# A change to a kernel

A Trainium2 kernel in raw Bass. Each change is traced through the code before it is run; then its result is given, and at the end why.

## The inputs

From the reference program:

~~~python
kernel_name = 'mk_xattn_ffn_d4_seqx_r8_6072d8'
~~~

The reference program's inputs, by name, type and shape:

~~~text
x: float32 [4, 512, 128]
ctx_1024: float32 [4, 32, 128]
mask_B_ik0: int32 [4]
mask_Bx1xSxS2_bk1: bool [4, 1, 512, 32]
L0_xattn_Wq: float32 [128, 512]
L0_xattn_Wk: float32 [128, 512]
L0_xattn_Wv: float32 [128, 512]
L0_xattn_Wo: float32 [512, 128]
L0_xattn_bo: float32 [128]
L0_ffn_gate_w: float32 [8, 128]
L0_ffn_gate_b: float32 [8]
L0_ffn_expert_bias: float32 [8]
L0_ffn_w1: float32 [8, 128, 512]
L0_ffn_b1: float32 [8, 512]
L0_ffn_w2: float32 [8, 512, 128]
L0_ffn_b2: float32 [8, 128]
L1_xattn_Wq: float32 [128, 128]
L1_xattn_Wk: float32 [128, 128]
L1_xattn_Wv: float32 [128, 128]
L1_xattn_Wo: float32 [128, 128]
L1_ffn_gate: float32 [128, 16]
L1_ffn_W1: float32 [16, 128, 256]
L1_ffn_b1: float32 [16, 256]
L1_ffn_W2: float32 [16, 256, 128]
L1_ffn_b2: float32 [16, 128]
L2_xattn_Wq: float32 [128, 128]
L2_xattn_bq: float32 [128]
L2_xattn_Wk: float32 [128, 128]
L2_xattn_bk: float32 [128]
L2_xattn_Wv: float32 [128, 128]
L2_xattn_bv: float32 [128]
L2_xattn_Wo: float32 [128, 128]
L2_xattn_bo: float32 [128]
L2_ffn_fast_b: float32 [16, 16]
L2_ffn_w_fc: float32 [512, 128]
L2_ffn_w_proj: float32 [128, 512]
L2_ffn_u: float32 [512, 16]
L2_ffn_v: float32 [16, 128]
L2_ffn_gate: float32 []
L3_xattn_Wq: float32 [128, 128]
L3_xattn_Wk: float32 [128, 128]
L3_xattn_Wv: float32 [128, 128]
L3_xattn_Wo: float32 [128, 128]
L3_ffn_signatures_raw: float32 [64, 128]
L3_ffn_knot_values: float32 [8]
L3_ffn_temperature: float32 [1]
L3_ffn_compress_w1: float32 [128, 32]
L3_ffn_compress_b1: float32 [32]
L3_ffn_compress_w2: float32 [32, 2]
L3_ffn_compress_b2: float32 [2]
L3_ffn_spline_w1: float32 [64, 2, 16]
L3_ffn_spline_b1: float32 [64, 16]
L3_ffn_spline_w2: float32 [64, 16, 1]
L3_ffn_spline_b2: float32 [64, 1]
L3_ffn_directions: float32 [64, 128]
L3_ffn_norm_gamma: float32 [128]
L3_ffn_norm_beta: float32 [128]
L3_ffn_output_scale: float32 [1]
~~~

## The kernel

This version passes the check below. Parts that the changes do not touch are left out, as marked.

~~~python
from contextlib import ExitStack
import concourse.bass as bass
from concourse import mybir
F32 = mybir.dt.float32
F32R = mybir.dt.float32r
U8 = mybir.dt.uint8
I32 = mybir.dt.int32
ALU = mybir.AluOpType
ACT = mybir.ActivationFunctionType
AX_X = mybir.AxisListType.X
P = 128
B, S, D = 4, 512, 128
W = S // P
SK = 32
H0, DH0, KW = 8, 64, 8
H, DH = 16, 8
# ... lines 17 to 20 left out
MOE = {1: (8, 4), 3: (16, 2)}
# ... lines 22 to 30 left out
SLOT_TILES = {l: T * TOPK[l] + MOE[l][0] - 1 for l in MOE}
# ... lines 32 to 37 left out
EARLY = {1: 4, 3: 12}
# ... lines 39 to 51 left out
def build(nc, A, out):
    ctx = ExitStack()
    with ctx:
# ... lines 55 to 61 left out
        bank = [ctx.enter_context(nc.psum_tensor(f"bank{i}", [P, 512], F32)) for i in range(8)]
        xT_ps, s_ps, e_ps, o_ps, y_ps = bank[0], bank[2:4], bank[4:6], [bank[6], bank[1]], bank[7]
# ... lines 64 to 66 left out
        mask16 = sb("mask16", H)
# ... lines 68 to 103 left out
        aB = {2: sb("aB2", B * 512), 4: VW0, 6: sb("aB6", B * 512)}
# ... lines 105 to 109 left out
        mx = sb("mx", 2 * H)
# ... lines 111 to 113 left out
        rs = sb("rs", 2 * H)
        on = sb("on", S)
        oT = sb("oT", S)
        xnT_all = sb("xnT_all", B * S)
# ... lines 118 to 189 left out
        sc7 = aB[4][:, 0:T * (NT + COMP)]
# ... lines 191 to 229 left out
        s_aB = sem("s_aB")
# ... lines 231 to 236 left out
        s_s = sem("s_s")
# ... lines 238 to 272 left out
        s_gat = [sem(f"s_gat{i}") for i in range(max(UNDER_WAY.values()))]
        s_yp = [sem(f"s_yp{r}") for r in range(PLACES)]
        s_scat = [sem(f"s_scat{b}") for b in range(B)]
        s_xs = [sem(f"s_xs{r}") for r in range(PLACES)]
        s_xt = sem("s_xt")
        s_xc = sem("s_xc")
        s_wc = sem("s_wc")
        s_hh = sem("s_hh")
        s_hr = sem("s_hr")
        s_my = sem("s_my")
        s_yb = sem("s_yb")
        s_ys = [sem(f"s_ys{r}") for r in range(PLACES)]
        s_gad = sem("s_gad")
        s_sum = sem("s_sum")
        s_h5, s_r5, s_q5 = sem("s_h5"), sem("s_r5"), sem("s_q5")
        s_sc, s_h7, s_hg7, s_cb7, s_th7 = (sem(n) for n in (
            "s_sc", "s_h7", "s_hg7", "s_cb7", "s_th7"))
        s_sg, s_ex, s_oh, s_ohP, s_ohT, s_tb, s_par, s_pw7, s_o7, s_op7 = (sem(n) for n in (
            "s_sg", "s_ex", "s_oh", "s_ohP", "s_ohT", "s_tb", "s_par", "s_pw7", "s_o7", "s_op7"))
        s_xb = sem("s_xb")
        s_ev = sem("s_ev")
        s_n7 = sem("s_n7")
        s_out = sem("s_out")
        def tile_of(buf, i, n=P):
            return buf[:, i * n:(i + 1) * n]
        def kept_of(l, b):
# ... lines 299 to 304 stand in the diff
            return bank[6][:, 0:(W + 1) * MOE[1][0]] if l == 1 else bank[0][:, 128:128 + (W + 1) * MOE[3][0]]
        def list_no(l):
            return 0 if l == 1 else 2
        def early_bank(l):
            return bank[7] if l == 1 else bank[3]
        def own_store(s):
            return s in SHARE
        def known_at(l, s):
            k = EARLY[l] + s - FROM[l]
            return (k,) if EARLY[l] <= k < SLOT_TILES[l] else ()
        def stored(l, s):
            u = s % PLACES
            if l == 3 and own_store(s):
                return s_yp[u], 16 * own_stores(u, s)
            return s_ys[u], 16 * (placed_by(l, u, s + 1) - (own_stores(u, s) if l == 3 else 0))
        def own_stores(u, s):
            return sum(own_store(k) for k in range(u, s + 1, PLACES))
        def placed_by(l, u, s):
            done = {1: 0, 3: len(range(u, SLOT_TILES[1], PLACES))}[l]
            return done + len(range(u, s, PLACES))
        res_before = {0: 0, 2: 4, 4: 8, 5: 12, 6: 16}
        att_before = {2: 0, 4: 4, 6: 8}
        moe_before = {1: 0, 3: 4}
        tile_before = {1: 0, 3: SLOT_TILES[1]}
        def placed(n):
            return s_scat[n % PLACED], 16 * (W + n // PLACED + 1)
# ... lines 331 to 511 left out
        def _(pool):
# ... lines 513 to 599 left out
            for b in range(B):
                nc.gpsimd.tensor_tensor(kB2[:, b * 512:(b + 1) * 512].rearrange("p (h j) -> p h j", h=H),
                                        kT[:, b * SK:(b + 1) * SK].unsqueeze(1).to_broadcast([P, H, SK]),
                                        mask16[:, :].unsqueeze(2).to_broadcast([P, H, SK]), ALU.mult).then_inc(s_kB, 1)
# ... lines 604 to 647 left out
            def subtract(t):
# ... lines 649 to 652 left out
                nc.gpsimd.tensor_tensor(tile_of(e_sb, t % 2, 512).rearrange("p (h j) -> p h j", h=H),
                                        tile_of(s_sb, t % 2, 512).rearrange("p (h j) -> p h j", h=H),
                                        mx[:, (t % 2) * H:(t % 2 + 1) * H].unsqueeze(2).to_broadcast([P, H, SK]), ALU.subtract).then_inc(s_sub, 1)
# ... lines 656 to 710 left out
        def _(dve):
# ... lines 712 to 740 left out
            def masked_keys(l):
                dve.wait_ge(s_kT, AL.index(l) + 1)
# ... lines 743 to 746 left out
            def masked_values(l):
                dve.wait_ge(s_v, AL.index(l) + 1)
                vb = vB[l][:, :].rearrange("p (t c) -> p t c", c=VC)
                v.tensor_tensor(vb[:, :, 0:HC * DH].rearrange("p t (h d) -> p t h d", h=HC),
                                bank[VALUES[l]][:, :].rearrange("p (t h d) -> p t h d", h=HC, d=DH),
                                mask4[:, :].unsqueeze(1).unsqueeze(3).to_broadcast([P, B * 4, HC, DH]), ALU.mult)
                if l == 4:
                    v.tensor_tensor(bo4[:, :], bo4[:, :], bank[2][:, 256:256 + D], ALU.add)
                v.tensor_copy(vb[:, :, HC * DH:VC], mask4[:, :].unsqueeze(1).to_broadcast([P, B * 4, HC])).then_inc(s_vB, 1)
# ... lines 756 to 773 left out
            def prepare5(stage):
                if stage == 0:
                    dve.wait_ge(s_c5, loads["s_c5"])
                    scale_of(wfc, 0, 4)
                elif stage == 1:
                    ternary(wfc, 0, 4)
                elif stage == 2:
                    dve.wait_ge(s_p5, 1)
                    v.tensor_copy(wfcT[:, :], bank[0][:, :])
                    scale_of(wpj, 0, 1)
                elif stage == 3:
                    ternary(wpj, 0, 1)
                elif stage == 4:
                    dve.wait_ge(s_p5, 2)
                    v.tensor_copy(wpjT[:, :], bank[1][:, :]).then_inc(s_v5, 1)
                    dve.wait_ge(s_p5, 3)
                    v.tensor_copy(t1[:, :], bank[0][0:16, 0:P]).then_inc(s_v5, 1)
                else:
                    dve.wait_ge(s_p5, 4)
                    v.scalar_tensor_tensor(wfcT[:, :], bank[1][:, :], gate5[:, 0:1], wfcT[:, :], ALU.mult, ALU.add).then_inc(s_v5, 1)
            def prepare7(stage):
                if stage == 1:
                    prepare7_clusters()
                    return
                dve.wait_ge(s_c7, loads["s_c7"])
                v.tensor_scalar(sgq[:, 0:NT], raw[:, :], 0.3, None, ALU.is_gt)
                v.tensor_scalar(sgq[:, NT:2 * NT], raw[:, :], -0.3, None, ALU.is_lt)
                dve.drain()
                v.tensor_tensor(sgq[:, 0:NT], sgq[:, 0:NT], sgq[:, NT:2 * NT], ALU.subtract)
                dve.drain()
                v.tensor_tensor(sgq[:, 0:NT], sgq[:, 0:NT], raw[:, :], ALU.subtract)
                dve.drain()
                sigs = rhs7[:, CL:CL + NT]
                v.tensor_tensor(sigs, raw[:, :], sgq[:, 0:NT], ALU.add)
                dve.drain()
# ... lines 809 to 827 left out
            def w_scores(b):
                s = s_ps[b % 2][:, 0:256].rearrange("p (g j) -> p g j", j=KW)
# ... lines 830 to 858 left out
            def gating(l, b):
                E = MOE[l][0]
                w_ = [P, W, E]
                def tiles(buf):
                    return buf[:, 0:W * E].rearrange("p (w e) -> p w e", w=W)
                if l == 1:
                    dve.wait_ge(s_g, b + 1)
                    dve.wait_ge(s_rstd, norm_no(1, b) + 1)
                    if b == 0:
                        dve.wait_ge(s_c0, loads["s_c0"])
                        dve.wait_ge(s_bo8, 2)
                    v.tensor_tensor(tiles(gv), tiles(bank[1]), of_norm(rstd, 1, b).unsqueeze(2).to_broadcast(w_), ALU.mult).then_inc(s_gr, 1)
                    dve.drain()
                    v.tensor_tensor(tiles(gv), tiles(gv), gbe[:, :].unsqueeze(1).to_broadcast(w_), ALU.add)
                    dve.drain()
                    first_largest(tiles(gsel), tiles(gv), E, W).then_inc(s_sel, 1)
                    return
                dve.wait_ge(s_g, B + b + 1)
                for w in range(W):
                    t = b * W + w
                    v.max(tile_of(top, t, 8), xT_ps[:, w * E:(w + 1) * E])
                dve.drain()
                for w in range(W):
                    t = b * W + w
                    v.max_index(tile_of(top_i, w, 8), tile_of(top, t, 8), xT_ps[:, w * E:(w + 1) * E])
                dve.drain()
                v.tensor_copy(top_f[:, :], top_i[:, :])
                dve.drain()
                ranked = top_f[:, :].rearrange("p (w k) -> p k w", w=W)[:, 0:3]
                chosen = choice[:, :].rearrange("p (k w e) -> p k w e", k=3, w=W)
                each = [P, 3, W, E]
                v.tensor_tensor(chosen, iota[:, :].unsqueeze(1).unsqueeze(1).to_broadcast(each), ranked.unsqueeze(3).to_broadcast(each), ALU.is_equal)
                dve.drain()
                v.tensor_reduce(gsel[:, 0:W * E], choice[:, :].rearrange("p (k n) -> p n k", k=3), AX_X, ALU.add).then_inc(s_sel, 1)
            def route(l, b):
                E = MOE[l][0]
                K, n = TOPK[l], W * E
                dve.wait_ge(s_rank, (b + 1) if l == 1 else B + b + 1)
                placed = ranks_at(l)
                picks = gsel if l == 1 else choice
                v.tensor_tensor(slot_at[:, 0:n].rearrange("p (w e) -> p w e", w=W), placed[:, 0:n].rearrange("p (w e) -> p w e", w=W),
                                kept_of(l, b - 1).unsqueeze(1).to_broadcast([P, W, E]), ALU.add)
                v.tensor_tensor(kept_of(l, b), kept_of(l, b - 1), placed[:, n:n + E], ALU.add).then_inc(s_rk, 1)
                dve.drain()
                if l == 1 and b == 3:
                    v.tensor_scalar(zero_at[0:1, :], kept_of(l, 3)[0:1, :], 1.0, None, ALU.add).then_inc(s_za, 1)
                v.tensor_tensor(slot_k[:, 0:K * n].rearrange("p (k n) -> p k n", k=K), picks[:, 0:K * n].rearrange("p (k n) -> p k n", k=K),
                                slot_at[:, 0:n].unsqueeze(1).to_broadcast([P, K, n]), ALU.mult)
                dve.drain()
                v.tensor_reduce(slot_f[:, 0:K * W], slot_k[:, 0:K * n].rearrange("p (t e) -> p t e", e=E), AX_X, ALU.add)
                dve.drain()
                v.tensor_copy(slots[:, :].rearrange("p (k t) -> p k t", k=3)[:, 0:K, b * W:(b + 1) * W],
                              slot_f[:, 0:K * W].rearrange("p (k w) -> p k w", k=K)).then_inc(s_slot, 1)
            def early_list(l, stage):
                E, M, NS, Z = MOE[l][0], EARLY[l], SLOT_TILES[l], SLOT_TILES[3]
# ... lines 914 to 935 left out
                else:
                    dve.wait_ge(s_lr, no + 1)
                    v.tensor_scalar(filled[0:E, Z - NS:Z], at[0:E, 320:320 + NS], float(P), None, ALU.mult)
                    v.tensor_copy(at_list[l][:, 0:M], at[0:1, 256:256 + M])
                    v.tensor_copy(es_late[l][:, LAG:LAG + M], at[0:1, 272:272 + M]).then_inc(s_es, 1)
            def tile_list(l, stage):
                E, NS, Q, M = MOE[l][0], SLOT_TILES[l], segs[l], EARLY[l]
                no, Z = list_no(l), SLOT_TILES[3]
                if stage == 0:
                    n = B * NS
# ... lines 946 to 948 left out
                    v.scalar_tensor_tensor(filled[0:E, Z:Z + n].rearrange("p (b n) -> p b n", b=B), rounded[0:E, 0:n].rearrange("p (b n) -> p b n", b=B), ROUND,
                                           filled[0:E, Z - NS:Z].unsqueeze(1).to_broadcast([E, B, NS]), ALU.subtract, ALU.max)
                    dve.drain()
                    v.tensor_tensor(lens[0:E, 0:n], filled[0:E, Z:Z + n], filled[0:E, Z - NS:Z - NS + n], ALU.subtract).then_inc(s_ln, 1)
                elif stage == 1:
                    found = list_bank(l)[0:NS, 256:256 + 3 * Q + 2]
                    dve.wait_ge(s_le, no + 2)
                    v.tensor_scalar(reach[l][0:NS, 1:Q + 1], found[:, 0:Q], number[0:NS, 0:1], None, ALU.is_le)
                    dve.drain()
                    v.tensor_tensor(one_seg[0:NS, 0:Q + 1], reach[l][0:NS, 0:Q + 1], reach[l][0:NS, 1:Q + 2], ALU.subtract)
                    dve.drain()
                    both = picked[0:NS, 0:2 * (Q + 1)].rearrange("p (i q) -> p i q", i=2)
                    v.tensor_tensor(both, one_seg[0:NS, 0:Q + 1].unsqueeze(1).to_broadcast([NS, 2, Q + 1]),
                                    found[:, Q:3 * Q + 2].rearrange("p (i q) -> p i q", i=2), ALU.mult)
                    dve.drain()
                    v.tensor_reduce(of_f[0:NS, 0:2], both, AX_X, ALU.add).then_inc(s_lo, 1)
                else:
                    dve.wait_ge(s_lr, no + 2)
                    v.tensor_copy(at_list[l][:, M:NS], list_bank(l)[0:1, M:NS])
                    v.tensor_copy(es_late[l][:, LAG + M:LAG + NS], list_bank(l)[0:1, 64 + M:64 + NS]).then_inc(s_es, 1)
# ... lines 969 to 1016 left out
            masked_values(2)
# ... lines 1018 to 1031 left out
            w_scores(1)
            fold_bias(0)
            w_probs(0)
            w_scores(2)
            fold_bias(1)
            w_probs(1)
            add_w(0)
            w_scores(3)
            fold_bias(2)
            w_probs(2)
            add_w(1)
            gating(1, 0)
            fold_bias(3)
            w_probs(3)
            add_w(2)
            route(1, 0)
            gating(1, 1)
            add_w(3)
            route(1, 1)
            gating(1, 2)
            route(1, 2)
            early_list(1, 0)
            gating(1, 3)
            early_list(1, 1)
            early_list(1, 2)
            route(1, 3)
# ... lines 1058 to 1064 stand in the diff
                    v.tensor_tensor(s[0:SK], s[0:SK], cap4[0:SK, :].unsqueeze(1).to_broadcast([SK, H, SK]), ALU.min)
                    dve.drain()
                if l == 6:
                    if t >= 2:
                        dve.wait_ge(s_sub, g - 1)
                    kept = tile_of(s_sb, t % 2, 512).rearrange("p (h j) -> p h j", h=H)
                    v.tensor_tensor(kept, s, cap6[:, t * SK:(t + 1) * SK].unsqueeze(1).to_broadcast([P, H, SK]), ALU.min).then_inc(s_cs, 1)
                    dve.drain()
                    v.tensor_reduce(m, kept, AX_X, ALU.max).then_inc(s_mx, 1)
                    return
                v.tensor_reduce(m, s, AX_X, ALU.max)
                dve.drain()
                if t >= 2:
                    dve.wait_ge(s_e, g - 1)
                v.tensor_tensor(tile_of(e_sb, t % 2, 512).rearrange("p (h j) -> p h j", h=H), s,
                                m.unsqueeze(2).to_broadcast([P, H, SK]), ALU.subtract).then_inc(s_sub, 1)
            def normalise(l, p):
                g = att_before[l] * W + 2 * p
                o = o_ps[p % 2][:, 0:8 * VC].rearrange("p (c v) -> p c v", c=8)
                r = rs[:, :].rearrange("p (c h) -> p c h", c=8)
                dve.wait_ge(s_o, g + 2)
                v.reciprocal(r, o[:, :, HC * DH:VC])
                dve.drain()
                if p % 2 == 0 and p:
                    dve.wait_ge(s_oP, att_before[l] + p // 2)
                v.tensor_tensor(tile_of(on, p % 2, 2 * P).rearrange("p (c h d) -> p c h d", c=8, h=HC),
                                o[:, :, 0:HC * DH].rearrange("p c (h d) -> p c h d", h=HC),
                                r.unsqueeze(3).to_broadcast([P, 8, HC, DH]), ALU.mult).then_inc(s_on, 1)
            def period(l, t):
                if 0 <= t + 1 < T:
                    max_sub(l, t + 1)
# ... lines 1096 to 1127 left out
            def moe(l):
# ... lines 1129 to 1131 left out
                    if s >= PLACES:
                        dve.wait_ge(*stored(l, s - PLACES))
                    dve.wait_ge(s_my, s + (tb + 1))
                    v.tensor_tensor(tile_of(ys, s % PLACES), bank[6 + s % 2][:, 0:P], b2all[:, bass.ds(e * P, P)], ALU.add).then_inc(s_yb, 1)
                def weight(s, e):
                    if s >= RING:
                        dve.wait_ge(s_hh, s + (tb + 1 - RING))
                    v.tensor_copy(w1s[l][s % RING], wall[:, bass.ds(e * n, n)]).then_inc(s_wc, 1)
                NS = SLOT_TILES[l]
                if l == 1:
                    dve.wait_ge(s_wall, 32)
                    dve.wait_ge(s_b2l, 16)
                else:
                    dve.wait_ge(s_wall, 64)
                    dve.wait_ge(s_b2l, 32)
                dve.wait_ge(s_es, list_no(l) + 1)
                experts = dict(enumerate(v_loads(es_late[l][0:1, LAG:LAG + EARLY[l]], E)))
                for s in range(NS):
                    experts.pop(s - LAG - 1, None)
                    if s == FROM[l]:
                        dve.wait_ge(s_es, list_no(l) + 2)
                    for k in known_at(l, s):
                        experts[k] = v_loads(es_late[l][0:1, k + LAG:k + LAG + 1], E)[0]
                    weight(s, experts[s])
                    if s >= LAG:
                        add_bias(s - LAG, experts[s - LAG])
                    if s % 2:
                        dve.drain()
                    beside(l, s)
                    if l == 3 and s in (NS - 4, NS - 2):
# ... lines 1162 to 1167 stand in the diff
            def v_loads(src, E):
                _, values = nc.values_load_multi_w_load_instructions(src, engines=(mybir.EngineType.DVE,), min_val=0, max_val=E - 1,
                                                                        skip_runtime_bounds_check_because="a minimum on the chip bounds them")
                return values
            def beside(l, s):
# ... lines 1173 to 1183 stand in the diff
                    if s == 7:
                        masked_values(6)
                    if s == 12:
                        dve.wait_ge(s_set, 11)
                        v.copy_predicated(cap6[:, :], mask_u8[:, :], neg3[:, :])
                    if s in (10, 18):
                        gate_weights((s - 10) // 8)
                    if s in (50, 52, 54):
                        add_experts(3, 0, ((s - 50) // 2,))
                    if s == 56:
                        stats_of(norm_no(4, 0), 0)
            moe(1)
# ... lines 1196 to 1218 stand in the diff
            masked_keys(4)
# ... lines 1220 to 1228 stand in the diff
                for c in range(4):
                    r = tile_of(r5, c % 2, S)
                    dve.wait_ge(s_r5, b * 4 + (c + 1))
                    v.tensor_tensor(tile_of(h_sb, (b % 2) * 4 + c, S), r, r, ALU.mult).then_inc(s_q5, 1)
            for t in range(-1, 18):
                period(4, t)
            squares(0)
            squares(1)
            period(4, 20)
            for b in range(2):
                add_y(5, b)
                stats_of(24 + b, b)
                squares(b + 2)
            add_y(5, 2)
            stats_of(26, 2)
            add_y(5, 3)
            def c7_(i):
                return c7[:, i * T * 8:(i + 1) * T * 8]
            def per_tile(i):
                return c7_(i).rearrange("p (w n) -> p w n", w=T)
            n_sc = CL + NT + COMP
            half = T // 2
            def tiles_of(hf):
                return slice(hf * half, (hf + 1) * half)
            def of_half(i, hf):
                return c7_(i)[:, hf * half * 8:(hf + 1) * half * 8]
# ... lines 1255 to 1383 left out
        def _(act):
# ... lines 1385 to 1390 left out
            def all_of(b):
                return tile_of(xnT_all, b, S)
# ... lines 1393 to 1417 left out
            def turned(l, b):
                n = norm_no(l, b)
                act.wait_ge(s_xT, n + 1)
                if l == 4:
                    a.activation(all_of(b), xT_ps[:, :], ACT.Identity, bias=ones[:, 0:1]).then_inc(s_xnT, 1)
                else:
                    a.copy(all_of(b), xT_ps[:, :]).then_inc(s_xnT, 1)
# ... lines 1425 to 1439 left out
            def period(l, t):
                if l == 6 and t == 4:
                    turned(6, 3)
                if t >= 11 and t % W == 3 and t < 11 + T:
                    turned(l + 1, (t - 11) // W)
                if 0 <= t < T:
                    copy(l, t)
                if l == 4 and t - 1 in LATE:
                    turned(4, LATE.index(t - 1) + 1)
# ... lines 1449 to 1452 left out
                if l == 4 and t in LATE:
                    normed(4, LATE.index(t) + 1)
# ... lines 1455 to 1458 left out
            def prepare2(stage):
# ... lines 1460 to 1462 left out
                else:
                    b = stage - 1
                    act.wait_ge(s_a, b + 1)
                    a.copy(aB[2][:, b * 512:(b + 1) * 512], bank[b % 2][:, :]).then_inc(s_aB, 1)
# ... lines 1467 to 1471 left out
            def products(l, parts=range(4)):
                for g in parts:
                    act.wait_ge(s_a, 4 * AL.index(l) + g + 1)
                    a.copy(aB[l][:, :].rearrange("p (b g n) -> p g b n", b=B, g=4)[:, g],
                           bank[PRODUCTS[l][g]][:, :].rearrange("p (b n) -> p b n", b=B)).then_inc(s_aB, 1)
            def moe(l):
                E, C = MOE[l]
                tb = tile_before[l]
                NS = SLOT_TILES[l]
# ... lines 1481 to 1485 left out
                def relu(s, e):
                    u = s % 2
                    act.wait_ge(s_hh, s + (tb + 1))
                    if s >= 2 or tb:
                        act.wait_ge(s_my, s + (tb - 1))
                    for c in range(C):
                        i = a.activation(hT[:, u * 512 + c * P:u * 512 + (c + 1) * P], bank[2 + u][:, c * P:(c + 1) * P],
                                         ACT.Relu, bias=b1[l][:, bass.ds(e * C + c, 1)])
                    i.then_inc(s_hr, 1)
                def experts_of(at, count):
                    _, values = nc.values_load_multi_w_load_instructions(es_late[l][0:1, bass.ds(at, count)], engines=(mybir.EngineType.Activation,), min_val=0, max_val=E - 1,
                                                                         skip_runtime_bounds_check_because="one line of a segment is read for each slot")
                    return values
                act.wait_ge(s_es, list_no(l) + 1)
                experts = dict(enumerate(experts_of(LAG, EARLY[l])))
                for s in range(NS):
                    if s == FROM[l]:
                        act.wait_ge(s_es, list_no(l) + 2)
                    for k in known_at(l, s):
                        experts[k] = experts_of(k + LAG, 1)[0]
                    rows(s)
                    if s >= 1:
                        relu(s - 1, experts.pop(s - 1))
                    if l == 3 and 9 <= s < 13:
                        products(6, (s - 9,))
                    if l == 3 and s == 14:
# ... lines 1512 to 1519 stand in the diff
            first_xT(0)
            act.wait_ge(s_kP, 1)
            a.activation(kT0[:, :], bank[0][:, :], ACT.Copy, scale=DH0 ** -0.5).then_inc(s_k0, 1)
            act.wait_ge(s_aP, 1)
            a0 = A0[:, :].rearrange("p (t h j) -> p h t j", h=H0, j=KW)
            for g in range(2):
                for h in range(4):
                    i = a.copy(a0[:, 2 * h + g], bank[2 + g][:, h * P:(h + 1) * P].rearrange("p (t j) -> p t j", j=KW))
            i.then_inc(s_a0, 1)
            first_xT(1)
            first_xT(2)
            prepare2(0)
            first_xT(3)
            w_exp(0)
            w_exp(1)
            prepare2(1)
            w_copy(0)
            prepare2(2)
            w_exp(2)
            w_copy(1)
            prepare2(3)
            turned(1, 0)
            prepare2(4)
            w_exp(3)
            turned(1, 1)
            w_copy(2)
            normed(1, 0)
            w_copy(3)
            turned(1, 2)
            normed(1, 1)
            turned(1, 3)
            normed(1, 2)
            normed(1, 3)
# ... lines 1553 to 1560 stand in the diff
                    turned(3, (t - 6) // W)
                if 0 <= t < T:
                    copy(2, t)
                if t + 1 < T:
                    exp(2, t + 1)
                if t >= 7 and t % W == 3:
                    normed(3, (t - 7) // W)
            for t in range(-1, 17):
                period2(t)
            keys46()
            period2(17)
            period2(18)
            period2(19)
            products(4)
            moe(3)
            def relu5(b):
                for c in range(4):
                    act.wait_ge(s_h5, b * 4 + (c + 1))
                    if b or c >= 2:
                        act.wait_ge(s_q5, b * 4 + (c - 1))
                    a.activation(tile_of(r5, c % 2, S), bank[2 + c][:, :], ACT.Relu).then_inc(s_r5, 1)
            for t in range(-1, 18):
                period(4, t)
            relu5(0)
            for t in (18, 19):
                period(4, t)
# ... lines 1587 to 1591 left out
            turned(6, 0)
            relu5(3)
            normed(6, 1)
            turned(6, 1)
            normed(6, 2)
            period(6, -1)
            turned(6, 2)
# ... lines 1599 to 1629 left out
            turned(7, 2)
            normed(7, 3)
            turned(7, 3)
# ... lines 1633 to 1658 left out
        def _(pe):
# ... lines 1660 to 1699 left out
            def w_scores(b):
# ... lines 1701 to 1705 left out
                for w in range(W):
                    i = mm(s_ps[b % 2][:, w * 64:(w + 1) * 64], tile_of(xnT_all, b * W + w), A0[:, (b * W + w) * 64:(b * W + w + 1) * 64], start=True, stop=True)
# ... lines 1708 to 1728 left out
            def logits(l, b):
                E = MOE[l][0]
                pe.wait_ge(s_xnT, 4 * l + b + 1)
                if l == 1:
                    pe.wait_ge(s_aB, B)
# ... lines 1734 to 1737 left out
                for w in range(W):
                    i = mm(out_[:, w * E:(w + 1) * E], tile_of(xnT_all, b * W + w), g_, start=True, stop=True)
                i.then_inc(s_g, 1)
            def ranks(l, b):
                E = MOE[l][0]
                out_ = ranks_at(l)
                pe.wait_ge(s_sel, (b + 1) if l == 1 else B + b + 1)
                if b:
                    pe.wait_ge(s_rk, b if l == 1 else B + b)
                elif l == 1:
                    pe.wait_ge(s_c0, loads["s_c0"])
                    pe.wait_ge(s_vw, B)
                mm(out_[:, 0:(W + 1) * E], tri[:, :], gsel[:, 0:(W + 1) * E], start=True, stop=False, skip_group_check=True)
                for t in range(W):
                    i = mm(out_[:, (t + 1) * E:(W + 1) * E].rearrange("p (n e) -> p n e", e=E), ones[:, :],
                           gsel[:, t * E:(t + 1) * E].unsqueeze(1).to_broadcast([P, W - t, E]), start=False, stop=(t == W - 1), skip_group_check=True)
                i.then_inc(s_rank, 1)
            def early_list(l, stage):
                E, M, NS = MOE[l][0], EARLY[l], SLOT_TILES[l]
                no, at = list_no(l), early_bank(l)
                Q = WHOLE * E
# ... lines 1759 to 1772 left out
                else:
# ... lines 1774 to 1776 left out
                    for k in range(WHOLE):
                        i = mm(at[0:E, 320:320 + NS], one_seg[0:M, k * E:(k + 1) * E], ones[0:M, 0:NS], start=(k == 0), stop=(k == WHOLE - 1))
                    i.then_inc(s_lr, 1)
            def tile_list(l, stage):
                E, NS, Q, N = MOE[l][0], SLOT_TILES[l], segs[l], 3 * segs[l] + 2
                no, at, Z = list_no(l), list_bank(l), SLOT_TILES[3]
                if stage == 0:
                    pe.wait_ge(s_es, no + 1)
                    pe.wait_ge(s_rk, B if l == 1 else 2 * B)
                    mm(at[0:E, 0:B * NS], less0[0:1, 0:E], onerow[0:1, 0:B * NS], start=True, stop=False, skip_group_check=True)
                    for b in range(B):
                        m = mm(at[0:E, b * NS:(b + 1) * NS], kept_of(l, b)[0:1, :], onerow[0:1, 0:NS], start=False, stop=(b == B - 1), skip_group_check=True)
                    m.then_inc(s_lc, 1)
                elif stage == 1:
                    pe.wait_ge(s_ln, no + 2)
                    mm(at[0:NS, 256:256 + N], slot_no[0:2, 0:NS], span_at[l][0:2, 0:N], start=True, stop=False, skip_group_check=True)
                    mm(at[0:NS, 256 + Q:256 + 2 * Q], filled[0:E, Z - NS:Z], span_to[l][0:E, 2 * KINDS * Q:], start=False, stop=False, skip_group_check=True)
                    for k in range(KINDS):
                        i = mm(at[0:NS, 256:256 + 2 * Q], lens[0:E, k * NS:(k + 1) * NS], span_to[l][0:E, 2 * k * Q:2 * (k + 1) * Q], start=False, stop=(k == KINDS - 1), skip_group_check=True)
                    i.then_inc(s_le, 1)
                else:
                    pe.wait_ge(s_lo, no + 2)
                    for i in range(2):
                        m = mm(at[0:1, i * 64:i * 64 + NS], of_f[0:NS, i:i + 1], ident[0:NS, 0:NS], start=True, stop=True)
                    m.then_inc(s_lr, 1)
            def turn_x(l, b):
                n = norm_no(l, b)
                src = {1: tile_of(x, b, S), 2: tile_of(x, b, S), 3: tile_of(x, b, S), 7: tile_of(xn7, b, S)}.get(l, xn)
                if l == 1:
                    pe.wait_ge(s_res, b + 2)
                    pe.wait_ge(s_aB, 3)
                elif l == 2:
                    pe.wait_ge(s_gad, b + 1)
                elif l == 3:
                    pe.wait_ge(s_res, res_before[2] + b + 2)
                    if b:
                        pe.wait_ge(s_rk, B + b)
                else:
                    pe.wait_ge(s_xn, rows_no(l, b) + 1)
                pe.wait_ge(s_xnT, n)
                for w in range(W):
                    i = nc.tensor.transpose(tile_of(xT_ps, w), tile_of(src, w), ident[:, :])
                i.then_inc(s_xT, 1)
            def scores(l, t):
                g = att_before[l] * W + t
                if t % W == 0:
                    pe.wait_ge(s_xnT, norm_no(l, t // W) + 1)
                if t >= 2 and l == 6:
# ... lines 1825 to 1831 stand in the diff
                    i = nc.tensor.transpose(tile_of(e_ps[t % 2], c), e_sb[:, (t % 2) * 512 + c * P:(t % 2) * 512 + (c + 1) * P], ident[:, :])
                i.then_inc(s_e, 1)
            def outputs(l, t):
                p, at = t // 2, (t % 2) * 4 * VC
                pe.wait_ge(s_eT, att_before[l] * W + t + 1)
                if p >= 2:
                    pe.wait_ge(s_on, att_before[l] * 2 + p - 1)
                elif l == 6:
                    pe.wait_ge(s_res, res_before[6] + p)
                for c in range(4):
                    i = mm(o_ps[p % 2][:, at + c * VC:at + (c + 1) * VC],
                           eT[:, (t % 2) * 512 + c * P:(t % 2) * 512 + (c + 1) * P],
                           vB[l][:, ((t // W) * 4 + c) * VC:((t // W) * 4 + c + 1) * VC], start=True, stop=True)
                i.then_inc(s_o, 1)
            def o_turn(l, b):
                pe.wait_ge(s_on, att_before[l] * 2 + 2 * b + 2)
                pe.wait_ge(s_res, b + (res_before[l] + 1))
                for w in range(W):
                    i = nc.tensor.transpose(tile_of(y_ps, w), tile_of(on, w), ident[:, :])
                i.then_inc(s_oP, 1)
            def project(l, b):
                pe.wait_ge(s_oT, att_before[l] + b + 1)
                for w in range(W):
                    i = mm(tile_of(y_ps, w), tile_of(oT, w), wo[l][:, :], start=True, stop=True)
                i.then_inc(s_y, 1)
            def period(l, t):
                if 0 <= t + 2 < T:
                    scores(l, t + 2)
# ... lines 1860 to 1863 left out
                if l == 4 and t - 1 in LATE:
                    turn_x(4, LATE.index(t - 1) + 1)
# ... lines 1866 to 1869 left out
                if l == 6 and t == 3:
                    turn_x(6, 3)
                if t >= 10 and t % W == 2 and t < 10 + T:
                    turn_x(l + 1, (t - 10) // W)
            def prepare2(stage):
# ... lines 1875 to 1887 left out
                else:
# ... lines 1889 to 1895 left out
                    else:
                        pe.wait_ge(s_aB, b - 1)
# ... lines 1898 to 1912 left out
            def products(l, parts=range(4)):
                i_l = AL.index(l)
                pe.wait_ge(s_kB, 4 + i_l)
                pe.wait_ge(s_vB, 2 if l == 4 or parts[0] == 0 else 3)
                for g in parts:
                    r = slice(32 * g, 32 * g + 32)
                    if l == 6 and g >= 2:
                        pe.wait_ge(s_aB, 8 + g - 1)
                    mm(bank[PRODUCTS[l][g]][:, :], wq[l][r, :], keys_of(l)[r, :], start=True, stop=True).then_inc(s_a, 1)
            def prepare5(stage):
                if stage < 2:
                    if stage == 0:
                        pe.wait_ge(s_c5, loads["s_c5"])
                        pe.wait_ge(s_aB, 4)
                    pe.wait_ge(s_v5, 1 + stage)
                    for c in range(4):
                        i = nc.tensor.transpose(tile_of(bank[stage], c), tile_of(ab, c), ident[:, :])
                    i.then_inc(s_p5, 1)
                    if stage == 1:
                        mm(bank[0][0:16, 0:P], fbT[:, :], v5[:, :], start=True, stop=True).then_inc(s_p5, 1)
                else:
                    pe.wait_ge(s_v5, 4)
                    mm(bank[1][:, :], t1[:, :], u5T[:, :], start=True, stop=True).then_inc(s_p5, 1)
            def moe(l):
# ... lines 1937 to 1939 left out
                NS = SLOT_TILES[l]
# ... lines 1941 to 1954 left out
                    _, values = nc.values_load_multi_w_load_instructions(es_late[l][0:1, bass.ds(at, count)], engines=(mybir.EngineType.PE,), min_val=0, max_val=E - 1,
                                                                         skip_runtime_bounds_check_because="one line of a segment is read for each slot")
                    return values
                def second(s, e):
                    pe.wait_ge(s_hr, s + (tb + 1))
                    if s >= 2 or tb:
                        pe.wait_ge(s_yb, s + (tb - 1))
                    for c in range(C):
                        y = mm(bank[6 + s % 2][:, 0:P], hT[:, (s % 2) * 512 + c * P:(s % 2) * 512 + (c + 1) * P],
                               wall[:, bass.ds(e * n + (WHALF + c * P), P)], start=(c == 0), stop=(c == C - 1))
                    y.then_inc(s_my, 1)
                pe.wait_ge(s_wall, 32 if l == 1 else 64)
                pe.wait_ge(s_es, list_no(l) + 1)
                experts = dict(enumerate(experts_of(LAG, EARLY[l])))
                if l == 3:
                    pe.wait_ge(s_aB, 8)
                    pe.wait_ge(s_vB, 2)
                for s in range(NS):
                    if s == FROM[l]:
                        pe.wait_ge(s_es, list_no(l) + 2)
                    for k in known_at(l, s):
                        experts[k] = experts_of(k + LAG, 1)[0]
                    turn(s)
                    if s == TURNED[l]:
                        tile_list(l, 2)
                    if s >= 1:
# ... lines 1981 to 1995 stand in the diff
            w_scores(1)
            w_values(0)
            prepare2(1)
            w_turn(0)
            prepare2(2)
            w_scores(2)
            w_values(1)
            w_out(0)
            w_turn(1)
            prepare2(3)
            w_out(1)
            prepare2(4)
            turn_x(1, 0)
            w_scores(3)
            w_values(2)
            logits(1, 0)
            turn_x(1, 1)
            w_turn(2)
            w_out(2)
            w_values(3)
            ranks(1, 0)
            logits(1, 1)
            turn_x(1, 2)
            w_turn(3)
            w_out(3)
            ranks(1, 1)
            logits(1, 2)
            turn_x(1, 3)
            ranks(1, 2)
            early_list(1, 0)
            logits(1, 3)
            early_list(1, 1)
            ranks(1, 3)
            early_list(1, 2)
            tile_list(1, 0)
            tile_list(1, 1)
            moe(1)
            def period2(t):
                if 0 <= t + 2 < T:
                    scores(2, t + 2)
                if t >= 5 and t % W == 1:
# ... lines 2037 to 2056 stand in the diff
            early_list(3, 1)
            o_turn(2, 3)
            early_list(3, 2)
            project(2, 3)
            values(4, (0, 1))
            turn_x(3, 3)
            values(4, (2,))
            logits(3, 3)
            value_bias()
            values(4, (3,))
            ranks(3, 3)
            tile_list(3, 0)
            products(4)
            tile_list(3, 1)
            moe(3)
            def hidden5(b):
                pe.wait_ge(s_xnT, norm_no(5, b) + 1)
                for c in range(4):
                    if b:
                        pe.wait_ge(s_r5, b * 4 + (c - 3))
                    mm(bank[2 + c][:, :], tile_of(wfcT, c), tile_of(xnT_all, b, S), start=True, stop=True).then_inc(s_h5, 1)
            def second5(b):
                pe.wait_ge(s_q5, b * 4 + 4)
                if b < 2:
                    pe.wait_ge(s_on, 4 * B - 1 + b)
                else:
                    pe.wait_ge(s_res, b + res_before[5])
# ... lines 2084 to 2098 left out
            turn_x(6, 0)
            hidden5(3)
            second5(2)
            turn_x(6, 1)
            second5(3)
            pe.wait_ge(s_aB, 12)
# ... lines 2105 to 2107 left out
            turn_x(6, 2)
            def scores7(b):
                n = CL + NT + COMP
                pe.wait_ge(s_xnT, norm_no(7, b) + 1)
                for w in range(W):
                    i = mm(bank[2 + b][:, w * n:(w + 1) * n], tile_of(xnT_all, b * W + w), rhs7[:, :], start=True, stop=True)
# ... lines 2114 to 2134 left out
            turn_x(7, 2)
            scores7(2)
            turn_x(7, 3)
# ... lines 2138 to 2145 left out
def lists(np):
# ... lines 2147 to 2149 left out
    for l in MOE:
        E, K = MOE[l][0], KINDS
        Q = K * E
# ... lines 2153 to 2170 left out
def constants(np):
# ... lines 2172 to 2181 left out
    return {
# ... lines 2183 to 2188 left out
        "mask16": (rows[:, None] // DH == np.arange(H)[None, :]).astype(f),
# ... lines 2190 to 2244 left out
~~~

## The check

Each version is built for the chip and then run in the instruction-level simulator with its race detector on. The run must end, and the outputs must be finite and agree with the reference within bounds. A version can fail by a data race, a semaphore race, a deadlock, NaN or inf, wrong values, a read of memory that it has not written, or a refusal by the build. The simulator fills memory that was never written with NaN and refuses most reads of bytes that still belong to an earlier tile. The race detector takes semaphore waits and drains, with what follows from them, as order. Queue order serves between TensorE's matmuls and transposes, except in the row-tile case below; on another engine it does not order a compute instruction's write after an earlier compute instruction's read, whatever the distance. It also counts as data races, when nothing orders them, two engines on one PSUM bank and 32-partition quadrant, reads included; two matmuls from different row tiles of one tiling mode into one bank and quadrant; and two Pool instructions in which different Q7 cores both read or both write the same 16 partitions, the cores being counted from each operand's start partition. A wait on an engine's compute instruction covers its earlier compute instructions. Most reads of SBUF or PSUM bytes last written under another tensor's name are refused, padding included.

## Change 1, to the kernel above

~~~diff
--- before.py
+++ after.py
@@ -299,6 +299,8 @@
             return base0[:, 0:MOE[l][0]] if b < 0 else base[:, b * 16:b * 16 + MOE[l][0]]
         def one_bank(b):
             return bank[(1, 6)[b % 2]]
+        def s_of(l, t):
+            return bank[1] if l == 2 and t == 0 else s_ps[t % 2]
         def table_bank(w):
             return bank[(2, 3, 0, 7, 4, 5, 1, 6)[w // 2]]
         def ranks_at(l):
@@ -1058,7 +1060,7 @@
             tile_list(1, 0)
             def max_sub(l, t):
                 g = att_before[l] * W + t
-                s = s_ps[t % 2][:, :].rearrange("p (h j) -> p h j", h=H)
+                s = s_of(l, t)[:, :].rearrange("p (h j) -> p h j", h=H)
                 m = mx[:, (t % 2) * H:(t % 2 + 1) * H]
                 dve.wait_ge(s_s, g + 1)
                 if l == 4 and t % W == 0:
@@ -1162,6 +1164,8 @@
                         add_experts(3, 1, ((s + 4 - NS) // 2,))
                 for s in range(NS - LAG, NS):
                     add_bias(s, experts[s])
+                    if l == 1 and s == NS - 3:
+                        max_sub(2, 0)
                 if l == 3:
                     add_experts(3, 1, (2,))
                     stats_of(norm_no(4, 1), 1)
@@ -1173,11 +1177,11 @@
                 if s in LISTED[l]:
                     tile_list(l, 1 + LISTED[l].index(s))
                 if l == 1:
-                    if s in (5, 7, 11, 14, 18, 21):
-                        prepare5((5, 7, 11, 14, 18, 21).index(s))
-                    if s in (16, 19):
-                        prepare7((s - 16) // 3)
-                    if s == 22:
+                    if s in (5, 7, 10, 13, 17, 19):
+                        prepare5((5, 7, 10, 13, 17, 19).index(s))
+                    if s in (15, 18):
+                        prepare7((s - 15) // 3)
+                    if s == 20:
                         add_experts(1, 0)
                         stats_of(norm_no(2, 0), 0)
                 else:
@@ -1196,23 +1200,23 @@
             def period2(t):
                 if t + 1 < T:
                     max_sub(2, t + 1)
-                if t >= 8 and t % W == 0:
-                    route(3, (t - 8) // W)
+                if t >= 6 and t % W == 2:
+                    gating(3, (t - 6) // W)
                 if t == 16:
                     early_list(3, 0)
                 if t >= 2 and t % 2 == 0 and t < T + 2:
                     normalise(2, (t - 2) // 2)
-                if t in (-1, 1, 3):
-                    b = (-1, 1, 3).index(t) + 1
+                if t >= 7 and t % W == 3:
+                    route(3, (t - 7) // W)
+                if t in (0, 2, 3):
+                    b = (0, 2, 3).index(t) + 1
                     add_experts(1, b)
                     stats_of(norm_no(2, b), b)
                 if t >= 5 and t % W == 1:
                     b = (t - 5) // W
                     add_y(2, b)
                     stats_of(norm_no(3, b), b)
-                if t >= 7 and t % W == 3:
-                    gating(3, (t - 7) // W)
-            for t in range(-1, 17):
+            for t in range(17):
                 period2(t)
             early_list(3, 1)
             centre_queries()
@@ -1220,9 +1224,9 @@
             early_list(3, 2)
             masked_keys(6)
             period2(17)
+            period2(18)
+            masked_values(4)
             period2(19)
-            masked_values(4)
-            period2(20)
             tile_list(3, 0)
             moe(3)
             def squares(b):
@@ -1512,8 +1516,11 @@
                         gate_exp()
                 if l == 3:
                     normed(4, 0)
+                if l == 1:
+                    turned(2, 0)
                 relu(NS - 1, experts[NS - 1])
-                turned(l + 1, 0)
+                if l == 3:
+                    turned(4, 0)
             def gate_exp():
                 act.wait_ge(s_gsub, 1)
                 a.activation(gk[:, :], gk[:, :], ACT.Exp).then_inc(s_gexp, 1)
@@ -1553,8 +1560,8 @@
             act.wait_ge(s_cm, loads["s_cm"])
             moe(1)
             def period2(t):
-                if t in (1, 3, 5):
-                    turned(2, (1, 3, 5).index(t) + 1)
+                if t in (1, 4, 5):
+                    turned(2, (1, 4, 5).index(t) + 1)
                 if t >= 5 and t % W == 1:
                     copy_o(2, (t - 5) // W)
                 if t >= 6 and t % W == 2:
@@ -1825,7 +1832,7 @@
                     pe.wait_ge(s_cs, t - 1)
                 elif t >= 2:
                     pe.wait_ge(s_sub, g - 1)
-                mm(s_ps[t % 2][:, :], tile_of(xnT_all, t), aB[l][:, (t // W) * 512:(t // W + 1) * 512], start=True, stop=True).then_inc(s_s, 1)
+                mm(s_of(l, t)[:, :], tile_of(xnT_all, t), aB[l][:, (t // W) * 512:(t // W + 1) * 512], start=True, stop=True).then_inc(s_s, 1)
             def e_turn(l, t):
                 pe.wait_ge(s_exp, att_before[l] * W + t + 1)
                 for c in range(4):
@@ -1981,15 +1988,20 @@
                         hidden(s - 1)
                     if s >= 2:
                         second(s - 2, experts.pop(s - 2))
-                    if l == 1 and s in (7, 14, 18):
-                        prepare5((7, 14, 18).index(s))
+                    if l == 1 and s in (7, 13, 17):
+                        prepare5((7, 13, 17).index(s))
                     if l == 3 and s == 6:
                         values(6, range(B))
                     if l == 3 and 8 <= s < 12:
                         products(6, (s - 8,))
+                if l == 1:
+                    turn_x(2, 0)
                 hidden(NS - 1)
+                if l == 1:
+                    scores(2, 0)
                 second(NS - 2, experts[NS - 2])
-                turn_x(l + 1, 0)
+                if l == 3:
+                    turn_x(4, 0)
                 second(NS - 1, experts[NS - 1])
             prepare2(0)
             w_scores(0)
@@ -2037,20 +2049,21 @@
                     o_turn(2, (t - 5) // W)
                 if t >= 6 and t % W == 2:
                     turn_x(3, (t - 6) // W)
-                if t >= 8 and t % W == 0:
-                    ranks(3, (t - 8) // W)
+                if t == 1:
+                    turn_x(2, 1)
                 if 0 <= t < T:
                     e_turn(2, t)
+                if t >= 7 and t % W == 3:
+                    ranks(3, (t - 7) // W)
                 if 0 <= t - 1 < T:
                     outputs(2, t - 1)
                 if t >= 5 and t % W == 1:
                     project(2, (t - 5) // W)
                 if t >= 6 and t % W == 2:
                     logits(3, (t - 6) // W)
-                if t in (0, 2, 4):
-                    turn_x(2, (0, 2, 4).index(t) + 1)
-            pe.wait_ge(s_aB, 4)
-            for t in range(-2, 17):
+                if t in (3, 4):
+                    turn_x(2, t - 1)
+            for t in range(-1, 17):
                 period2(t)
             early_list(3, 0)
             keys46()
~~~

### Trace

1. The diff, hunk by hunk:
 - `s_of(l, t)`: scores(2,0) go to bank[1], all others to `s_ps[t % 2]` (banks 2, 3).
 - `max_sub` reads through `s_of`.
 - DVE `moe`: `max_sub(2, 0)` after `add_bias` of s = NS-3.
 - DVE `beside`: prepare5 at 5,7,10,13,17,19; prepare7 at 15,18; `add_experts(1, 0)` with its stats at 20 instead of 22.
 - DVE `period2`: gating(3) at t%4==2, route(3) at t%4==3, add_experts(1,1..3) at t = 0,2,3, loop from 0, tail 17,18,19.
 - ACT `moe`: `turned(2, 0)` before the last relu. ACT `period2`: `turned(2, 1..3)` at 1,4,5.
 - PE scores: target via `s_of`.
 - PE `moe`: prepare5 at 7,13,17; `turn_x(2, 0)` before `hidden(NS - 1)`, `scores(2, 0)` after it.
 - PE `period2`: turn_x(2) at 1,3,4, ranks(3) at t%4==3, `pe.wait_ge(s_aB, 4)` removed, start at -1.

2. NS for l = 1. `SLOT_TILES = T * TOPK[l] + MOE[l][0] - 1`, with T = 16, TOPK taken as 1 and E = 8, gives 23, which matches the old last-trip `s == 22`. So s runs 0..22 and NS-3 = 20. `max_sub(2, 0)` runs only if 20 lies in `range(NS - LAG, NS)`, so LAG must be at least 3. The value of LAG is left out. PE issues `second(s - 2)` at trip s, and a lag of 3 fits.

3. Removed `s_aB` wait. Scores(2,0) reads aB[2], copied by ACT with four `s_aB` increments. `logits(1, b)` holds `pe.wait_ge(s_aB, B)` with B = 4, earlier on the same PE queue. That line closes it.

4. Do the three engines wait in a circle at the end of moe(1)?
 - PE trip 22 issues hidden(21) and second(20). Second(20) needs `s_yb` 19, which is add_bias(18), at DVE trip 21 for a lag of 3.
 - PE then runs turn_x(2,0), needing `s_gad` 1 and `s_xnT` 8. Add_experts(1,0) is at DVE trip 20, which is earlier.
 - ACT: relu(21) needs `s_hh` 22 and `s_my` 20, both met. Then turned(2,0) needs turn_x, and relu(22) needs hidden(22).
 - PE: hidden(22), then scores(2,0) on `s_xnT` 9 from turned(2,0), then second(21) and second(22).
 - DVE: weight(22), add_bias(20) on `s_my` 21 (second(20)), max_sub(2,0) on `s_s` 1, add_bias(21).
 Scores(2,0) needs nothing from add_bias(20) or later, so there is no cycle.

5. Can add_experts(1,0) at trip 20 wait for a tile that DVE has not biased? At lag 3, tiles 0..17 are biased. The list puts EARLY = 4 tiles first. `tile_list` then forms B kinds of `filled` counts, which appear to be the tiles touched through each batch. Batch 0 touches at most 4 + 7 = 11 tiles, so 15 tiles appear to suffice. The Pool lines that issue the gather are left out, so its exact wait cannot be read.

6. Bank[1] before scores(2,0). The last users are PE `prepare5(2)` at trip 17 and its DVE reader, stage 5 at trip 19. Scores(2,0) follows turn_x(2,0) and its `s_gad` wait. Its increment belongs to add_experts at DVE trip 20, after stage 5, if that left-out function raises it as its name and wait suggest. The same path orders turn_x's bank[0] write after stage 4's reads.

7. Bank[1] afterwards. `o_ps[1]` is bank[1], first written by outputs(2,2) at PE t=3. It waits `s_eT` 3, behind exp(2,2) and `s_sub` 3, after max_sub(2,0)'s reads. Ordered.

8. Bank[6] is the sharper question. Max_sub(2,0) now precedes add_bias(22), which reads bank[6], and outputs(2,0) writes bank[6] with only `s_eT` 1 as its own wait. That chain reaches only max_sub(2,0). However, PE t=1 starts with scores(2,3), g = 3, `pe.wait_ge(s_sub, g - 1)` = 2. The second increment comes from max_sub(2,1) in DVE period2(0), after add_bias(22). Outputs(2,0) follows in that period, so the read is covered.

9. Banks 2 and 3. Scores(2,1) at PE t=-1 writes bank[3], last read by relu(21); scores(2,2) writes bank[2], last read by relu(22). `second` waits `s_hr`, up to 23 for s = 22, before period2. Both are ordered. Bank[4] is first written by e_turn(2,0) on `s_exp` 1, after ACT has left moe.

10. The moved prepare5 stages.
 - PE trip 13 waits `s_v5` 2 from DVE stage 3 at trip 13. DVE gets there with `s_my` 11, second(10) at PE trip 12.
 - PE trip 17 waits `s_v5` 4 from DVE trip 17, which needs second(14), PE trip 16.
 - DVE stage 5 at 19 needs `s_p5` 4 from PE trip 17.
 - Trips 10 and 18 are even, without the `if s % 2` drain just before `beside`. Drains at 9 and 11 surround stage 2, and 17 follows prepare7(0) at 15. Stage 4 after that drain writes wpjT and t1. The body of prepare7_clusters is left out; no shown operand overlaps.

11. Layer 2 turns.
 - turn_x(2,1) at PE t=1 needs `s_gad` 2 (DVE t=0); ACT turned(2,1) at t=1 follows, before scores(2,4) at PE t=2.
 - turn_x(2,2) ends PE t=3 with `s_gad` 3 from DVE t=2; turned(2,2) opens ACT t=4.
 - turn_x(2,3) ends PE t=4 with `s_gad` 4 from DVE t=3 and `s_xnT` 11; turned(2,3) is at ACT t=5, before copy_o(2,0) that project(2,0) needs.
 - turn_x(3,0) at PE t=6 waits `s_xnT` 12. No bank[0] overwrite precedes its read.

12. Gating and route.
 - DVE t=6: max_sub(2,7), then gating(3,0) waits `s_g` 5. PE t=6 reaches logits(3,0) through e_turn(2,6) and outputs(2,5), needing `s_exp` 7 and `s_on` 1, both earlier. Normalise(2,2) comes after gating, and nothing before those logits needs it.
 - ranks(3,0) at PE t=7 waits `s_sel` 5, after the max reads of bank[0]; route at DVE t=7 waits `s_rank`.
 - turn_x(3,1) at t=10 waits `s_rk` 5. Middle trips 10/11 and 14/15 repeat this.
 - Tail: gating(3,3) at 18, masked_values(4), route(3,3) at 19. PE issues logits(3,3), value_bias, values, ranks(3,3) in matching order. Early_list(3,0) at t=16 follows route(3,2) at 15.

13. SBUF effects of the early max_sub. It writes mx[:, 0:16] and `e_sb` tile 0 and counts `s_sub` once; DVE period2 starts at 0 with max_sub(2,1), so the count stays 16. The internal drain orders m before its use. Whether `e_sb` shares storage with a moe buffer is left out. The new bank[1] operand is legal: 512 fp32 is one bank, TensorE writes it and VectorE reads it. The Trainium skill's PSUM page forbids two engines on one bank and quadrant at once; steps 6 to 8 supply the semaphore order.

14. Weighing. No printed line shows a cycle or an unordered access. The riskiest access is outputs(2,0) into bank[6] after max_sub moved ahead of add_bias(22), closed by scores(2,3)'s `pe.wait_ge(s_sub, g - 1)`. Residual risk lies in LAG, Pool's gather wait and storage sharing, none of them shown. The forecast is a pass.

Verdict before the run: it passes the check (chance of passing: 77 in 100).

### Result

The version passed the check. It also gave the right result on a Trainium2 chip.

## Why change 1 passed

A near version deadlocked:

~~~text
DeadlockException: Deadlock detected!
simulate(): machine quiescent with 7 timeline(s) still parked — deadlock:
  Core 0: PE waits for DVE, DVE waits for PE.
  Core 0: PE is stuck at I-13413 (FusedRegOps, just before kernel.py:1970): s_yb (Sem223) is 18 and must be >= 19. DVE I-3121 (TensorTensor, kernel.py:1137) would add 1, but comes 7 instructions after I-3108, where DVE is stuck; 67 more instructions would add to it.
  Core 0: DVE is stuck at I-3108 (TensorReduce, kernel.py:1077): s_s (Sem153) is 0 and must be >= 1. PE I-9748 (Matmult, kernel.py:1835) would add 1, but comes 18 instructions after I-13413, where PE is stuck; 47 more instructions would add to it.
[cut]
~~~

From that version to this one:

~~~diff
--- before.py
+++ after.py
@@ -1161,10 +1161,10 @@
                         dve.drain()
                     beside(l, s)
-                    if l == 1 and s == NS - 2:
-                        max_sub(2, 0)
                     if l == 3 and s in (NS - 4, NS - 2):
                         add_experts(3, 1, ((s + 4 - NS) // 2,))
                 for s in range(NS - LAG, NS):
                     add_bias(s, experts[s])
+                    if l == 1 and s == NS - 3:
+                        max_sub(2, 0)
                 if l == 3:
                     add_experts(3, 1, (2,))
~~~

The easiest place to break is the hand-over between DVE and PE at the end of `moe(1)`. DVE's `max_sub(2, 0)` waits for `s_s` 1, and PE raises it only in `scores(2, 0)`. That call stands after the loop, so after `second(20)` in PE trip 22. `second(20)` waits `pe.wait_ge(s_yb, s + (tb - 1))` = 19, the increment of `add_bias(18)`.

The near version called `max_sub(2, 0)` in DVE trip NS - 2 = 21. Its message gives `s_yb` 18 with 19 required and `s_s` 0 with 1 required. So only `add_bias(0)` to `add_bias(17)` had run, which makes LAG 4. `add_bias(18)` belongs to trip 22, behind the stuck reduction, so each engine waited for the other.

Here `if l == 1 and s == NS - 3:` stands in the final loop over 19 to 22, after `add_bias(20)`. That one needs `s_my` 21 from `second(20)`, and `add_bias(18)` is already done, so PE can reach `scores(2, 0)`. PE issues it before `second(21)`, and `second(22)` needs only `s_yb` 21. The cycle is open on both sides. The deciding rule comes from the code's waits and in-order queues, confirmed by the message.

The trace in hindsight. Step 4 decided it: its order of `second(20)`, `scores(2, 0)` and `add_bias(20)` is right, but it used step 2's guess of 3 for the left-out LAG. The near run shows 4.
False in step 4: "at DVE trip 21 for a lag of 3"; `add_bias(18)` runs in trip 22. At lag 3 `add_bias(18)` would stand before the near version's `max_sub(2, 0)`, so PE would not have stopped at `second(20)`; `weight(22)` would still stand behind that call, and `hidden(22)`, whose body is left out, stands before `scores(2, 0)`.
False in step 5: "tiles 0..17 are biased"; at trip 20 they are 0..16.
False in step 10: "with `s_my` 11, second(10) at PE trip 12"; it is `s_my` 10, `second(9)`, trip 11. Also "which needs second(14), PE trip 16"; it is `second(13)`, trip 15.
Pool's gather wait and storage sharing rested on left-out lines; the pass raised no fault there.

To carry over. When a wait on another engine is moved into the tail of a software-pipelined loop, list what that engine must still finish before it raises the semaphore, and check that each increment it needs stands before the moved wait, using the real lag.
